# A change to a kernel

A Trainium2 kernel in Tile. Each change is traced through the code before it is run; then its result is given, and at the end why.

## The inputs

The reference program's inputs, by name, type and shape:

~~~text
L0_attn_x: float32 [16, 512, 128]
L0_attn_W_DKV: float32 [128, 32]
L0_attn_W_UK: float32 [32, 128]
L0_attn_W_UV: float32 [32, 128]
L0_attn_W_UQ: float32 [128, 128]
L0_attn_W_O: float32 [128, 128]
L0_ffn_wqkv: float32 [2, 128, 1536]
L0_ffn_q_scale: float32 [2, 64]
L0_ffn_k_scale: float32 [2, 64]
L0_ffn_wo: float32 [2, 512, 128]
L0_ffn_ln_g: float32 [2, 128]
L0_ffn_ln_b: float32 [2, 128]
L0_ffn_w1: float32 [2, 128, 682]
L0_ffn_b1: float32 [2, 682]
L0_ffn_w2: float32 [2, 341, 128]
L0_ffn_b2: float32 [2, 128]
L0_c: float32 [16, 128]
L0_wmod: float32 [128, 768]
~~~

## The kernel

This version passes the check below. Parts that the changes do not touch are left out, as marked.

~~~python
from contextlib import ExitStack
import concourse.bass as bass
import concourse.tile as tile
from concourse import bass_utils, mybir
from concourse.masks import make_identity
from concourse._compat import with_exitstack
F32 = mybir.dt.float32
I32 = mybir.dt.int32
F32R = mybir.dt.float32r
BF = mybir.dt.bfloat16
AF = mybir.ActivationFunctionType
ALU = mybir.AluOpType
AX = mybir.AxisListType
PSUM = bass.MemoryType.PSUM
DRAM = bass.MemoryType.DRAM
NEG = -1.0e30
EPS = 1.0e-5
PT0, PT1, PT2 = (3, 3, 2)
TB, TF, TV = (-3.3, (1.02, 1.4, 2.1), 0.84)
TO = (2.3, 1.75)
TA = (-8.0, -7.4, -7.0, -6.6, -6.0, -5.8, -5.4)
TX, TG, TS = (-12.0, -6.0, (-4.5, -3.3))
TD = (6.6, 7.7, 7.9, 8.5, 9.5, 9.9, 10.3, 11.1)
TDM = (6.6, 7.7, 7.9, 8.5, 10.3, 10.7, 11.1, 12.0)
TDL = (5.2, 6.3, 6.4, 6.9, 7.7, 8.1, 8.5, 9.0)
LP, LV = (0.019, 1.192)
LQ = (0.0, 0.01, 0.02, 1.6)
LN = (0.563, 0.62, 1.3, 1.62, 2.62)
LE = tuple(-0.4 + 0.1 * i for i in range(8))
LC = (-0.58, -0.5, -0.57, -0.48, 0.05, 0.45, 1.3, 1.31, 1.75, 1.76)
LW = (2.53, 2.54, 2.55, 2.56)
T0, T1 = (0.0, -1.0)
LP0, LP1 = (-3.063, 0.706)
MT = (-3.0, -1.044, -0.081, 0.079, 0.264, 0.82, 0.69, 1.583, 0.71, 0.968, 1.97, 2.863)
EARLY, LS = 14, (0.3, 0.9, 2.0)
MTL = (-8.0, -6.5)
UA, UC, UM = (8.3, 8.033, 6.3)
GA, GM, GL = (0.037, 2.139, 0.75)
FB = (2, 2, 2, 2, 3, 6, 5, 4)
BK = (3, 2, 2)
EC = (0, 0, 0, 0, 0, 0, 0, 0, 0, 0, 0, 0, 0)
class Plan:
    def __init__(self):
        self.steps = []
    def due(self, t, steps, dt=0.0):
        for i, f in enumerate(steps):
            self.steps.append((t + i * dt, len(self.steps), f))
    def run(self):
        for _, _, f in sorted(self.steps, key=lambda x: x[:2]):
            f()
def lazy(make, n):
    made = []
    def step(i):
        def f():
            if not made:
                made.append(make())
                assert len(made[0]) == n
            made[0][i]()
        return f
    return [step(i) for i in range(n)]
@with_exitstack
def kernel_body(
    ctx: ExitStack,
    tc: tile.TileContext,
    x: bass.AP,
    w_dkv: bass.AP,
    w_uk: bass.AP,
    w_uv: bass.AP,
    w_uq: bass.AP,
    w_o: bass.AP,
    wqkv: bass.AP,
    q_scale: bass.AP,
    k_scale: bass.AP,
    wo: bass.AP,
    ln_g: bass.AP,
    ln_b: bass.AP,
    w1: bass.AP,
    b1: bass.AP,
    w2: bass.AP,
    b2: bass.AP,
    c: bass.AP,
    wmod: bass.AP,
    rope: bass.AP,
    out: bass.AP,
):
    nc = tc.nc
    B, T, D = x.shape
    assert T == 512 and D == 128
    DEPTH = wqkv.shape[0]
    NL = w_dkv.shape[1]
    NH, HD = 16, 8
    LH, LD = 8, 64
    INNER = LH * LD
    HID = w2.shape[1]
    NB = T // 128
    ASC = 1.0 / (HD ** 0.5)
    QKS = 8.0
    const = ctx.enter_context(tc.tile_pool(name="const", bufs=1))
    dram = ctx.enter_context(tc.tile_pool(name="dram", bufs=1, space=DRAM))
    psum = ctx.enter_context(tc.tile_pool(name="ps", bufs=1, space=PSUM))
    pair_stack = ctx.enter_context(ExitStack())
    pairs = pair_stack.enter_context(tc.tile_pool(name="pw", bufs=1, space=PSUM))
    later = {}
    turn = {}
    pending = {}
    def bank(tag, bufs):
        where = psum if tag == "m" else later["ps"]
        return where.tile([128, 512], F32, tag=tag, bufs=bufs, name=f"ps_{tag}")
    def two_banks():
        return pairs.tile([128, 2, 512], F32, tag="w", bufs=3, name="ps_w")
    def third(tag):
        i = turn[tag] = (turn.get(tag, -1) + 1) % 3
        if i == 2:
            return bank("x", 1)
        if tag == "e":
            for f in list(pending.values()):
                f()
            return later["e"][:, i, :]
        return bank(tag, BK[2])
    def copy(i, dst, src):
        (nc.scalar.copy, nc.vector.tensor_copy, nc.gpsimd.tensor_copy)[EC[i]](dst, src)
    def ps_s():
        return bank("s", BK[0])
    EXP_SET = "natural_log_exp_and_others"
    table = {"exp": None, "gelu": None}
    def act(kind, *a, **k):
        other = table["gelu" if kind == "exp" else "exp"]
        if kind == "exp" and table["set"] != "exp":
            pre = nc.scalar.preload_act_table_set(EXP_SET)
            if other is not None:
                after(pre, other)
            table["pre"] = pre
        table["set"] = kind
        ins = nc.scalar.activation(*a, **k)
        if kind == "exp":
            after(ins, table["pre"])
        elif other is not None:
            after(ins, other)
        table[kind] = ins
        return ins
    def after(ins, first):
        tc.add_manual_dep(
            ins.ins,
            first.ins.name,
            mybir.DependencyInfo(mybir.DependencyClass.NoSync, mybir.DependencyReason.DATA),
            reason="table set",
        )
    table["set"] = None
    strict = {"on": False}
    def matmul(*a, **k):
        ins = nc.tensor.matmul(*a, **k)
        return tc.keep_in_program_order(ins) if strict["on"] else ins
    def transpose(*a):
        ins = nc.tensor.transpose(*a)
        return tc.keep_in_program_order(ins) if strict["on"] else ins
    def in_order(f):
        def g():
            strict["on"] = True
            f()
            strict["on"] = False
        return g
    def rsqrt_steps(pool, v, shape, tag, eng, bufs=2):
        y = pool.tile(shape, F32, tag=tag + "y", bufs=bufs, name=tag + "y")
        t = pool.tile(shape, F32, tag=tag + "t", bufs=2, name=tag + "t")
        def s0():
            act("exp", t, v, AF.Ln)
            act("exp", y, t, AF.Exp, scale=-0.5)
        def s1():
            eng.tensor_tensor(t, y, y, ALU.mult)
        def s2():
            eng.scalar_tensor_tensor(t, t, -0.5, v, ALU.mult, ALU.mult)
        def s3():
            eng.scalar_tensor_tensor(y, t, 1.5, y, ALU.add, ALU.mult)
        def s2p():
            eng.tensor_tensor(t, t, v, ALU.mult)
            eng.tensor_scalar(t, t, -0.5, 1.5, ALU.mult, ALU.add)
        def s3p():
            eng.tensor_tensor(y, y, t, ALU.mult)
        return y, [s0, s1] + ([s2p, s3p] if eng is nc.gpsimd else [s2, s3])
    ident = const.tile([128, 128], F32, name="ident")
    make_identity(nc, ident)
    identb = const.tile([128, 128], BF, name="identb")
    nc.vector.tensor_copy(identb, ident)
    idm = const.tile([128, 2, 128], BF, name="idm")
    maskd = const.tile([128, 2, 128], BF, name="maskd")
    nc.gpsimd.memset(idm, 0.0)
    nc.gpsimd.memset(maskd, 0.0)
    for half in range(2):
        for a in range(2):
            v = idm[64 * half : 64 * half + 64, a, :]
            nc.gpsimd.affine_select(
                v, v, pattern=[[-1, 128]], compare_op=ALU.not_equal, fill=1.0, base=64 * a, channel_multiplier=1
            )
            v = maskd[64 * half : 64 * half + 64, a, :]
            nc.gpsimd.affine_select(
                v, v, pattern=[[-1, 128]], compare_op=ALU.is_ge, fill=NEG, base=64 * a, channel_multiplier=1
            )
    masks = []
    for first in (False, True):
        m = const.tile([128, 128], BF, name=f"maskl{int(first)}")
        nc.gpsimd.memset(m, 0.0)
        for half in range(2):
            mh = m[64 * half : 64 * half + 64]
            nc.gpsimd.affine_select(
                mh, mh, pattern=[[1, 128]], compare_op=ALU.is_ge, fill=-NEG, base=0, channel_multiplier=-1
            )
            nc.gpsimd.affine_select(
                mh, mh, pattern=[[-1, 128]], compare_op=ALU.is_ge, fill=-NEG, base=64, channel_multiplier=1
            )
        if first:
            nc.gpsimd.memset(m[0:64, 0:64], -NEG)
        masks.append(m)
    ones = const.tile([128, 128], F32, name="ones")
    nc.gpsimd.memset(ones, 1.0 / D)
    ys = const.tile([128, B, T + 1], F32, name="ys")
    nc.vector.memset(ys[64:128, :, 0:1], 0.0)
    mod = const.tile([128, 5, B], F32, name="mod")
    x1d = dram.tile([B * NB, 128, D], F32, name="x1d")
    wts = ctx.enter_context(tc.tile_pool(name="wts", bufs=1))
    weights = [{} for _ in range(DEPTH)]
    def load(other=False, **k):
        if other:
            return nc.scalar.dma_start(**k)
        return tc.keep_in_program_order(nc.sync.dma_start(**k))
    def split(src, shape, name):
        hi = wts.tile(shape, F32R, tag=name + "h", name=name + "h")
        lo = wts.tile(shape, F32R, tag=name + "l", name=name + "l")
        tc.keep_in_program_order(nc.scalar.copy(hi, src))
        tc.keep_in_program_order(nc.gpsimd.tensor_tensor(lo, src, hi.bitcast(F32), ALU.subtract))
        return hi, lo
    def stage(shape):
        t = wts.tile([128, 3 * INNER], F32, tag="stage", name="stage")
        n = 1
        for k in shape[1:]:
            n *= k
        v = t[:, :n]
        return v if len(shape) == 2 else v.rearrange("p (a b) -> p a b", a=shape[1])
    def weights_attn(l):
        W = weights[l]
        st_ = {}
        def f1():
            st_["t"] = stage([128, 3 * INNER])
            load(out=st_["t"], in_=wqkv[l])
        def g1():
            W["qkv"] = split(st_["t"], [128, 3 * INNER], "wq")
        def f2():
            st_["t"] = stage([128, 4, D])
            load(out=st_["t"], in_=wo[l].rearrange("(c p) d -> p c d", p=128))
        def g2():
            W["o"] = split(st_["t"], [128, 4, D], "wo")
        def f3():
            qk = st_["qk"] = wts.tile([128, 2, LD], F32, tag="qks", name="qks")
            load(out=qk[:, 0, :], in_=q_scale[l].unsqueeze(0).to_broadcast([128, LD]))
            load(out=qk[:, 1, :], in_=k_scale[l].unsqueeze(0).to_broadcast([128, LD]))
            rp = st_["t"] = stage([128, NB, 4 * LD]).rearrange("p n (j d) -> p n j d", j=4)
            load(out=rp, in_=rope.rearrange("n p j d -> p n j d"))
        def g3():
            k_ = st_["qk"][:, 1, :]
            tc.keep_in_program_order(nc.gpsimd.tensor_scalar(k_, k_, -QKS, None, ALU.mult))
            tab = W["tab"] = wts.tile([128, NB, 4, LD], F32, tag="tab", name="tab")
            for j in range(4):
                tc.keep_in_program_order(
                    nc.gpsimd.tensor_tensor(
                        tab[:, :, j, :],
                        st_["t"][:, :, j, :],
                        st_["qk"][:, j // 2, :].unsqueeze(1).to_broadcast([128, NB, LD]),
                        ALU.mult,
                    )
                )
        return [f1, g1, f2, g2, f3, g3]
    def weights_mlp(l):
        W = weights[l]
        st_ = {}
        def f1():
            lg = wts.tile([128, 2], F32, tag="lg", name="lg")
            load(out=lg[:, 0:1], in_=ln_g[l].unsqueeze(1))
            load(out=lg[:, 1:2], in_=ln_b[l].unsqueeze(1))
            bb = W["b"] = wts.tile([128, 7], F32, tag="bb", name="bb")
# ... lines 279 to 305 left out
        def f2():
            t = stage([128, 3, D])
            nc.gpsimd.memset(t, 0.0)
            st_["2"] = t
            for i, (o, n) in enumerate(HC):
                load(out=t[:n, i, :], in_=w2[l, o : o + n, :])
        def g2():
            W["2"] = split(st_["2"], [128, 3, D], "w2")
        return [f1, g1, f2, g2]
    tl_stack, at_stack = ctx.enter_context(ExitStack()), ctx.enter_context(ExitStack())
    tl = tl_stack.enter_context(tc.tile_pool(name="tl", bufs=1))
    at = at_stack.enter_context(tc.tile_pool(name="at", bufs=1, side="right"))
    wqp = at.tile([128, D], F32, name="wqp")
    wkp = at.tile([128, D], F32, name="wkp")
    wvp = at.tile([128, D], F32, name="wvp")
    wo_a = tl.tile([128, D], F32, name="wo_a")
    gad = dram.tile([B, D], F32, name="gad")
    gates = {}
    def load_gates(i):
        t = gates[i] = tl.tile([128, 2 * D], F32, tag="gab", bufs=2, name="gab")
        load(out=t, in_=gad[2 * i : 2 * i + 2].rearrange("b d -> (b d)").unsqueeze(0).to_broadcast([128, 2 * D]))
    prep_stack = ExitStack()
    pp = prep_stack.enter_context(tc.tile_pool(name="prep", bufs=1))
    c_sb = pp.tile([B, D], F32, name="c_sb")
    wm = stage([128, 6 * D])
    wd = pp.tile([128, NL], F32, name="wd")
    wuk = pp.tile([NL, D], F32, name="wuk")
    wuv = pp.tile([NL, D], F32, name="wuv")
    wuq = pp.tile([128, D], F32, name="wuq")
    def prep_loads():
        nc.scalar.dma_start(out=wm, in_=wmod)
        nc.scalar.dma_start(out=wuq, in_=w_uq)
        nc.sync.dma_start(out=wd, in_=w_dkv)
        nc.scalar.dma_start(out=wuk, in_=w_uk)
        nc.sync.dma_start(out=wuv, in_=w_uv)
        nc.scalar.dma_start(out=wo_a, in_=w_o)
    scT = pp.tile([128, B], F32, name="scT")
    def prep_silu():
        e = pp.tile([B, D], F32, name="e")
        act("exp", e, c_sb, AF.Exp, scale=-1.0)
        nc.vector.tensor_scalar(e, e, 1.0, None, ALU.add)
        nc.vector.reciprocal(e, e)
        nc.vector.tensor_tensor(e, e, c_sb, ALU.mult)
        p = bank("m", BK[2])
        nc.tensor.transpose(p[:, :B], e, ident[:B, :B])
        nc.vector.tensor_copy(scT, p[:, :B])
# ... lines 352 to 364 left out
    def prep_q():
        nc.vector.tensor_copy(
            wqp.rearrange("p (d h) -> p d h", h=NH), wuq.rearrange("p (h d) -> p d h", h=NH)
        )
    def prep_k():
        p = bank("m", BK[2])
        nc.tensor.transpose(p[:NL, :128], wd, ident)
        wdT = pp.tile([NL, 128], F32, name="wdT")
        nc.vector.tensor_copy(wdT, p[:NL, :128])
        p = bank("m", BK[2])
        nc.tensor.matmul(p[:, 0:128], lhsT=wdT, rhs=wuk, start=True, stop=True)
        nc.tensor.matmul(p[:, 128:256], lhsT=wdT, rhs=wuv, start=True, stop=True)
        nc.vector.tensor_copy(
            wkp.rearrange("p (d h) -> p d h", h=NH), p[:, 0:128].rearrange("p (h d) -> p d h", h=NH)
        )
        nc.scalar.copy(wvp, p[:, 128:256])
    def clamp(dst, src, tmp):
        nc.vector.tensor_scalar(tmp, src, 0.0, 2.0, ALU.is_ge, ALU.mult)
        nc.vector.scalar_tensor_tensor(dst, src, -1.0, src, ALU.mult, ALU.max)
        nc.vector.tensor_scalar(dst, dst, 0.25, None, ALU.max)
        nc.vector.scalar_tensor_tensor(dst, tmp, -1.0, dst, ALU.add, ALU.mult)
    def prep_gates():
        gt = pp.tile([128, B], F32, name="gt")
        gs = pp.tile([128, B], F32, name="gs")
# ... lines 389 to 392 left out
        ga = pp.tile([B, D], F32, name="ga")
        g0 = pp.tile([B, D], F32, name="g0")
        g1 = pp.tile([B, D], F32, name="g1")
# ... lines 396 to 398 left out
    NS = 4
# ... lines 400 to 402 left out
    def new_stack(i):
        q_ = at.tile([128, NH // 4, T], BF, name=f"qst{i}")
        k_ = at.tile([128, NH // 4, T], BF, name=f"kst{i}")
        for par in range(2):
            nc.sync.dma_start(
                out=k_[64 * par + R0 : 64 * par + R1], in_=minus.unsqueeze(1).to_broadcast([2, NH // 4, T])
            )
        qst.append(q_)
        kst.append(k_)
    def new_vau(i):
        v_ = at.tile([128, NB, NH * 9 + 24], F32, name=f"vau{i}")
        nc.gpsimd.memset(v_, 1.0)
        vau.append(v_)
    st = {}
    def load_x(b):
        t = tl.tile([128, NB, D], F32, tag="xt", bufs=6, name="xt")
        load(out=t, in_=x[b].rearrange("(n p) d -> p n d", p=128))
        st[b] = {"x": t}
    def lnorm(src, dst, pool=False):
        s6 = tl.tile([128, NB, 6], F32, tag="s6", bufs=2, name="s6")
        mv = tl.tile([128, NB, 2], F32, tag="mv", bufs=2, name="mv")
        ve = tl.tile([128, NB], F32, tag="ve", bufs=2, name="ve")
# ... lines 425 to 442 left out
    def stage_a(b):
        s = st[b]
        def a1():
            s["xn"] = tl.tile([128, NB, D], F32, tag="xn", bufs=2, name="xn")
            lnorm(s["x"], s["xn"], False)
        def a2():
            p = bank("m", BK[2])
            for n in range(NB):
                nc.tensor.transpose(p[:, n * 128 : (n + 1) * 128], s["xn"][:, n, :], ident)
            h = at.tile([128, T], F32, tag="hT", bufs=2, name="hT")
            nc.scalar.activation(h, p, AF.Identity, scale=mod[:, 0, b : b + 1], bias=mod[:, 1, b : b + 1])
            s["h"] = h
        def proj(w, key):
            def f():
                p = bank("m", BK[2])
                nc.tensor.matmul(p, lhsT=w, rhs=s["h"], start=True, stop=True)
                sp = at.tile([128, 3, T], BF, tag=key, bufs=2, name=key)
                rest = nc.vector if b == 0 else nc.gpsimd
                r = at.tile([128, T], F32, tag="spl", bufs=2, name="spl")
                copy(0, sp[:, 0, :], p)
                nc.vector.tensor_tensor(r, p, sp[:, 0, :], ALU.subtract)
                copy(1, sp[:, 1, :], r)
                rest.tensor_tensor(sp[:, 2, :], r, sp[:, 1, :], ALU.subtract)
                s[key] = sp
            return f
        def put(key):
            def f():
                sp = s[key]
                d = dram.tile([6, HD, NH, T], BF, tag=key + "d", bufs=3, name=key + "d")
                for o, n, part in ((0, 3, 0), (3, 2, 1), (5, 1, 2)):
                    src = sp[:, 0:n] if key == "kd" else sp[:, part : part + 1].to_broadcast([128, n, T])
                    load(b == 0 and key == "kd", out=d[o : o + n].rearrange("s d h t -> (d h) s t"), in_=src)
                s[key] = d
            return f
# ... lines 477 to 492 left out
    def load_stack(i):
        b, half = divmod(i, 2)
        for par in range(2):
            rows = slice(64 * par, 64 * par + R0)
            hs = slice(8 * par + 4 * half, 8 * par + 4 * half + 4)
            for st_, key in ((qst, "qd"), (kst, "kd")):
                load(b == 0 and key == "kd", out=st_[i % NS][rows], in_=st[b][key][:, :, hs, :].rearrange("s d h t -> (s d) h t"))
    def stacks(u):
        j = 2 * (u % 2)
        return (t[u // 2 % NS][:, j : j + 2] for t in (qst, kst))
    def stage_b(u):
# ... lines 504 to 527 left out
        def mmax(dst, src):
            nc.vector.tensor_reduce(dst, src, AX.X, ALU.max)
        def b3(hp):
            def f():
                if hp == 0:
                    s["mx", g] = at.tile([128, NB, 4], F32, tag="mx", bufs=2, name="mx")
                p = two_banks()
                for par in range(2):
                    mm(p, 0, hp, par, 3)
                mmax(s["mx", g][:, 3, hp::2], p)
            return f
        def b20(hp):
            def f():
                p = two_banks()
                for par in range(2):
                    mm(p, 0, hp, par, 2)
                for par in range(2):
                    mm(p, 384, hp, par, 0)
                mx = s["mx", g]
                mmax(mx[:, 2, hp::2], p[:, :, 0:384])
                mmax(mx[:, 0, hp::2], p[:, :, 384:512])
            return f
        def b1():
            p = two_banks()
            for hp in range(2):
                for par in range(2):
                    mm(p, 256 * hp, hp, par, 1)
            mmax(
                s["mx", g][:, 1, :].rearrange("p (r h) -> p r h", r=2),
                p.rearrange("p r (h k) -> p r h k", h=2),
            )
        def fin():
            mx = s["mx", g]
            nm = at.tile([128, NB, 4, 2], BF, tag="nm", bufs=2, name="nm")
            nc.gpsimd.tensor_copy(nm[:, :, :, 0], mx)
            nc.gpsimd.tensor_tensor(nm[:, :, :, 1], mx, nm[:, :, :, 0], ALU.subtract)
            s["nm", g] = nm
        def fin2():
            nm = s.pop(("nm", g))
            p = bank("m", BK[2])
            for n in range(NB):
                nc.tensor.matmul(
                    p[:8, n * 128 : (n + 1) * 128],
                    lhsT=nm[:, n].rearrange("p h s -> p (h s)"),
                    rhs=identb,
                    start=True,
                    stop=True,
                )
            nt = at.tile([8, T], BF, tag="nt", bufs=2, name="nt")
            copy(2, nt, p[:8, :])
            s["nt", g] = nt
        def fin3():
            nt = s.pop(("nt", g))
            for h in range(4):
                r0 = 64 * (h // 2) + R0
                load(out=qs[r0 : r0 + 2, h % 2, :], in_=nt[2 * h : 2 * h + 2, :])
        return [b3(0), b20(0), b1, b3(1), b20(1), fin, fin2, fin3]
    SEG = {0: (0, 0, 512), 1: (1, 0, 384), 3: (1, 384, 128), 2: (2, 0, 256)}
    def stage_c(u):
        b, g = divmod(u, 4)
        s = st[b]
        qs, ks = stacks(u)
        va = vau[b % 3]
        pts = {}
        def mm(p, off, kb, hp, par):
            r0 = 64 * par
            nc.tensor.matmul(
                p[:, par, off : off + T - 128 * kb],
                lhsT=ks[r0 : r0 + R1, hp, kb * 128 : (kb + 1) * 128],
                rhs=qs[r0 : r0 + R1, hp, kb * 128 : T],
                start=True,
                stop=True,
                skip_group_check=True,
            )
        def zero(v, n):
            nc.gpsimd.affine_select(
                v, v, pattern=[[0, n], [1, 128]], compare_op=ALU.is_ge, fill=0.0, base=0, channel_multiplier=-1
            )
        def c0(hp):
            def f():
                pt = at.tile([128, 2, 512], F32, tag="pt0", bufs=PT0, name="pt0")
                p = two_banks()
                for par in range(2):
                    mm(p, 0, 0, hp, par)
                    pts[2 * par + hp, 0] = pt[:, par, :]
                act("exp", pt, p, AF.Exp, scale=ASC)
                zero(pt[:, :, 0:128], 2)
            return f
        def c1(hp):
            def f():
                pt = at.tile([128, 2, 512], F32, tag="pt1", bufs=PT1, name="pt1")
                p = two_banks()
                for kb, off in ((1, 0), (3, 384)):
                    for par in range(2):
                        mm(p, off, kb, hp, par)
                for par in range(2):
                    pts[2 * par + hp, 1] = pt[:, par, :]
                act("exp", pt, p, AF.Exp, scale=ASC)
                for off in (0, 384):
                    zero(pt[:, :, off : off + 128], 2)
            return f
        def c2():
            pt = at.tile([128, 2, 2, 256], F32, tag="pt2", bufs=PT2, name="pt2")
            p = two_banks()
            for hp in range(2):
                for par in range(2):
                    mm(p, 256 * hp, 2, hp, par)
                    pts[2 * par + hp, 2] = pt[:, par, hp, :]
            act("exp", pt.rearrange("p r h k -> p r (h k)"), p, AF.Exp, scale=ASC)
            zero(pt.rearrange("p r h k -> p (r h) k")[:, :, 0:128], 4)
        def avk(kb):
            def f():
                if kb == 0:
                    pts["p"] = bank("m", BK[2])
                p = pts["p"]
                seg, off, n = SEG[kb]
                for hl in range(4):
                    h = 8 * (hl // 2) + 2 * g + hl % 2
                    mm_ = nc.tensor.matmul(
                        p[32 * hl : 32 * hl + 32, kb * 128 : T],
                        lhsT=va[:, kb, h * 9 : h * 9 + 32],
                        rhs=pts[hl, seg][:, off : off + n],
                        start=(kb == 0),
                        stop=(kb == 2),
                        skip_group_check=True,
                    )
                    if hl == 0:
                        tc.keep_in_program_order(mm_)
                if kb == 2:
                    if g % 2 == 0:
                        s["o"] = tl.tile([128, 2, T], F32, tag="o", bufs=2, name="o")
                    copy(3, s["o"][:, g % 2, :], p)
            return f
        def put():
            if g == 0:
                s["od"] = dram.tile([NH, HD + 1, T], F32, tag="od", bufs=2, name="od")
            if g % 2 == 0:
                return
            od = s["od"].rearrange("(r k j h) e t -> r k h e j t", r=2, k=2, j=2)
            for hl in range(4):
                load(out=od[hl // 2, g // 2, hl % 2], in_=s["o"][32 * hl : 32 * hl + HD + 1])
        return [c0(0), c0(1), c1(0), c1(1), c2] + [avk(kb) for kb in (0, 1, 3, 2)] + [put]
    def stage_d(b):
        s = st[b]
        def d1():
            s["ctx"] = tl.tile([128, T], F32, tag="ctx", bufs=2, name="ctx")
            s["rd"] = tl.tile([128, NH * T // 128], F32, tag="rd", bufs=2, name="rd")
            load(out=s["rd"], in_=s["od"][:, HD, :].rearrange("h (c t) -> h c t", c=8))
            load(out=s["ctx"], in_=s["od"][:, 0:HD, :])
        def d1r():
            tc.keep_in_program_order(nc.vector.reciprocal(s["rd"], s["rd"]))
            wog = s["wog"] = tl.tile([128, D], F32, tag="wog", bufs=2, name="wog")
            j = b % 2
            nc.gpsimd.tensor_tensor(wog, gates[b // 2][:, j * D : (j + 1) * D], wo_a, ALU.mult)
        def d1w():
            s["rdd"] = dram.tile([NH, T], F32, tag="rdd", bufs=2, name="rdd")
            load(out=s["rdd"].rearrange("h (c t) -> (h c) t", c=8), in_=s["rd"])
        def d1b():
            s["rb"] = tl.tile([128, T], F32, tag="rb", bufs=1, name="rb")
            load(out=s["rb"], in_=s["rdd"].unsqueeze(1).to_broadcast([NH, HD, T]))
        def d2():
            tc.keep_in_program_order(nc.gpsimd.tensor_tensor(s["ctx"], s["ctx"], s["rb"], ALU.mult))
            s["cT"] = s["ctx"]
        def d3():
            p = bank("m", BK[2])
            for n in range(NB):
                i_ = nc.tensor.matmul(
                    p[:, n * 128 : (n + 1) * 128],
                    lhsT=s["cT"][:, n * 128 : (n + 1) * 128],
                    rhs=s["wog"],
                    start=True,
                    stop=True,
                )
                if n == 0:
                    tc.keep_in_program_order(i_)
            xf = s["x"].rearrange("p n d -> p (n d)")
            nc.vector.tensor_tensor(xf, p, xf, ALU.add)
            s["xn2"] = tl.tile([128, NB, D], F32, tag="xn", bufs=2, name="xn2")
            lnorm(s["x"], s["xn2"], True)
        def d3w():
            load(out=x1d[b * NB : (b + 1) * NB].rearrange("n p d -> p n d"), in_=s["x"])
        def d4():
            p = bank("m", BK[2])
            for n in range(NB):
                nc.tensor.transpose(p[:, n * 128 : (n + 1) * 128], s["xn2"][:, n, :], ident)
            nc.scalar.activation(
                ys[0:64, b, 0:T], p[0:64], AF.Identity, scale=mod[0:64, 2, b : b + 1], bias=mod[0:64, 3, b : b + 1]
            )
            nc.scalar.activation(
                ys[64:128, b, 1 : T + 1],
                p[64:128],
                AF.Identity,
                scale=mod[64:128, 2, b : b + 1],
                bias=mod[64:128, 3, b : b + 1],
            )
            del st[b]
        return [d1, d1r, d1w, d1b, d2, d3, d3w, d4]
    HC = [(o, min(128, HID - o)) for o in range(0, HID, 128)]
    def mm3(p, wh, wl, mh, ml, start, stop):
        matmul(p, lhsT=wh, rhs=mh, start=start, stop=False)
        matmul(p, lhsT=wh, rhs=ml, start=False, stop=False)
        matmul(p, lhsT=wl, rhs=mh, start=False, stop=stop)
    pool = {}
    sl = {}
    FLAT = dict(zip(("hh", "hl", "sq", "t1", "t2", "r", "pr", "pT"), FB))
    FOUR = {"qT": ("wk", 2), "kT": ("wk", 2), "v1": ("wk", 2), "oh": ("wo", 1), "ol": ("wo", 1)}
    def flat(tag):
        return pool["wk"].tile([128, T], F32, tag=tag, bufs=FLAT[tag], name=tag)
    def four(tag):
        where, bufs = FOUR[tag]
        return pool[where].tile([128, 4, T], F32, tag=tag, bufs=bufs, name=tag)
    def small(tag, shape, bufs):
        return pool["wk"].tile(shape, F32, tag=tag, bufs=bufs, name=tag)
    def open_wk():
        at_stack.close()
        pair_stack.close()
        later["ps"] = ctx.enter_context(tc.tile_pool(name="pl", bufs=1, space=PSUM))
        later["e"] = later["ps"].tile([128, 2, 512], F32, name="ps_e")
        pool["wk"] = ctx.enter_context(tc.tile_pool(name="wk", bufs=1, side="right"))
    def open_wo():
        tl_stack.close()
        pool["wo"] = ctx.enter_context(tc.tile_pool(name="wo", bufs=1))
        pool["v2"] = []
        for i in range(2):
            v_ = pool["wo"].tile([128, NB, INNER], F32, name=f"v2_{i}")
            nc.gpsimd.memset(v_[0:64, 0, :], 0.0)
            pool["v2"].append(v_)
    def proj_steps(l, b):
        W = weights[l]
        s = sl[l, b] = {}
        y = ys[:, b, 0:T]
        def p0():
            hh = flat("hh").bitcast(F32R)
            hl = flat("hl").bitcast(F32R)
            copy(4, hh, y)
            nc.gpsimd.tensor_tensor(hl, y, hh.bitcast(F32), ALU.subtract)
            s["h"] = hh, hl
            s["q"] = four("qT")
            s["k"] = four("kT")
            s["v1"] = four("v1")
        def pair(n0):
            loc = {}
            def mm(n, j):
                cols = slice(n * 128, (n + 1) * 128)
                def f():
                    hh, hl = s["h"]
                    wqh, wql = W["qkv"]
                    p = ps_s()
                    wc = slice(j * INNER, (j + 1) * INNER)
                    matmul(p, lhsT=hh[:, cols], rhs=wqh[:, wc], start=True, stop=False)
                    matmul(p, lhsT=hh[:, cols], rhs=wql[:, wc], start=False, stop=False)
                    matmul(p, lhsT=hl[:, cols], rhs=wqh[:, wc], start=False, stop=True)
                    if j == 2:
                        copy(5, s["v1"][:, n, :], p)
                        return
                    if "ss" not in loc:
                        loc["ss"] = small("ss", [128, 2, 2, LH], 2)
                    pv = p.rearrange("p (h d) -> p h d", d=LD)
                    sq = flat("sq").rearrange("p (h d) -> p h d", d=LD)
                    nc.scalar.activation(sq, pv, AF.Square)
                    t1 = flat("t1").rearrange("p (h d) -> p h d", d=LD)
                    t2 = flat("t2").rearrange("p (h d) -> p h d", d=LD)
                    for k, t in enumerate((t1, t2)):
                        nc.vector.tensor_tensor(
                            t,
                            pv,
                            W["tab"][:, n, 2 * j + k, :].unsqueeze(1).to_broadcast([128, LH, LD]),
                            ALU.mult,
                        )
                    nc.vector.tensor_reduce(loc["ss"][:, n - n0, j, :], sq, AX.X, ALU.add)
                    r = flat("r").rearrange("p (h d) -> p h d", d=LD)
                    nc.gpsimd.tensor_tensor(
                        r.rearrange("p h (x d) -> p h x d", x=2),
                        t1.rearrange("p h (x d) -> p h x d", x=2),
                        t2.rearrange("p h (x d) -> p h x d", x=2)[:, :, ::-1, :],
                        ALU.add,
                    )
                    loc["r", n, j] = r
                return f
            def norm():
                ss = loc["ss"]
                nc.gpsimd.tensor_scalar(ss, ss, 1.0e-24, None, ALU.max)
                rk, nwt = rsqrt_steps(pool["wk"], ss, [128, 2, 2, LH], "rk", nc.gpsimd, 5)
                for f in nwt:
                    f()
                for n in (n0, n0 + 1):
                    s["rq", n] = rk[:, n - n0, 0, :]
                loc["rk"] = rk
            def kn(n):
                def f():
                    r = loc["r", n, 1]
                    nc.gpsimd.tensor_tensor(
                        r, r, loc["rk"][:, n - n0, 1, :].unsqueeze(2).to_broadcast([128, LH, LD]), ALU.mult
                    )
                return f
            def tr(n, j):
                def f():
                    p = third("m")
                    r = loc.pop(("r", n, j)).rearrange("p h d -> p (h d)")
                    for hp in range(4):
                        transpose(
                            p[:, hp * 128 : (hp + 1) * 128], r[:, hp * 128 : (hp + 1) * 128], ident
                        )
                    copy(
                        6 + j,
                        s["qk"[j]][:, :, n * 128 : (n + 1) * 128],
                        p.rearrange("p (c t) -> p c t", c=4),
                    )
                return f
            steps = []
            for n in (n0, n0 + 1):
                steps += [mm(n, 0), mm(n, 1), mm(n, 2), tr(n, 0)]
            return steps + [norm, kn(n0), kn(n0 + 1), tr(n0, 1), tr(n0 + 1, 1)]
        def shift_v():
            nc.sync.dma_start(out=pool["v2"][b % 2][64:128], in_=s["v1"][0:64])
            nc.sync.dma_start(out=pool["v2"][b % 2][0:64, 1:NB], in_=s["v1"][64:128, 0 : NB - 1])
        steps = [p0]
        for n in range(0, NB, 2):
            steps += pair(n)
        return steps + [shift_v]
    def chunk_steps(l, b, cc):
        s = sl[l, b]
        loc = {}
        q0 = 128 * cc
        mk = masks[int(cc == 0)]
        def s0(half):
            def f():
                pending[l, b, cc, half] = s1(half)
                for hp in (2 * half + 1, 2 * half):
                    for w in range(2):
                        k0 = q0 + 64 * w - 64
                        parts = [(0, k0, 128)] if k0 >= 0 else [(0, 0, 64), (64, 0, 64)]
                        for par in range(2):
                            r0 = 64 * par
                            for o, kk, n in parts:
                                matmul(
                                    later["e"][64 * w : 64 * w + 64, par, hp * 128 + o : hp * 128 + o + n],
                                    lhsT=s["q"][r0 : r0 + 64, hp, q0 + 64 * w : q0 + 64 * w + 64],
                                    rhs=s["k"][r0 : r0 + 64, hp, kk : kk + n],
                                    start=True,
                                    stop=True,
                                    skip_group_check=True,
                                )
            return f
        def s1(half):
            def f():
                if pending.pop((l, b, cc, half), None) is None:
                    return
                m = small("m", [128, 4], 6)
                den = small("den", [128, 4], 6)
                pr = flat("pr").rearrange("p (h k) -> p h k", h=4)
                for i in range(4):
                    hp, par = 2 * half + i // 2, i % 2
                    nc.vector.tensor_tensor_reduce(
                        pr[:, i, :],
                        later["e"][:, par, hp * 128 : (hp + 1) * 128],
                        mk,
                        s["rq", cc][:, 2 * hp + par : 2 * hp + par + 1],
                        3.0e38,
                        ALU.add,
                        ALU.min,
                        m[:, i : i + 1],
                    )
                loc[half] = pr, den, m
            return f
        def ex(half, i):
            def f():
                pr, den, m = loc[half]
                act(
                    "exp",
                    pr[:, i, :],
                    pr[:, i, :],
                    AF.Exp,
                    scale=-1.0,
                    bias=m[:, i : i + 1],
                    accum_out=den[:, i : i + 1],
                )
            return f
        def nrm(half):
            def f():
                pr, den, _ = loc[half]
                nc.vector.reciprocal(den, den)
                nc.gpsimd.tensor_tensor(pr, pr, den.unsqueeze(2).to_broadcast([128, 4, 128]), ALU.mult)
            return f
        def s2(half):
            def f():
                p = third("m")
                for i in range(4):
                    transpose(p[:, i * 128 : (i + 1) * 128], loc[half][0][:, i, :], ident)
                pT = flat("pT").rearrange("p (h q) -> p h q", h=4)
                copy(8 + half, pT.rearrange("p h q -> p (h q)"), p)
                loc["pT", half] = pT
            return f
        def s3(half):
            def f():
                if half == 0:
                    if cc == 0:
                        s["oh"] = four("oh").bitcast(F32R)
                        s["ol"] = four("ol").bitcast(F32R)
                    loc["p"] = third("m")
                p = loc["p"]
                for i in range(2):
                    hp = 2 * half + i
                    for w in range(2):
                        v = pool["v2"][b % 2] if w == 0 else s["v1"]
                        for par in range(2):
                            h = 2 * hp + par
                            matmul(
                                p[64 * par : 64 * par + 64, hp * 128 + 64 * w : hp * 128 + 64 * w + 64],
                                lhsT=v[:, cc, h * LD : (h + 1) * LD],
                                rhs=loc["pT", half][:, 2 * i + par, 64 * w : 64 * w + 64],
                                start=True,
                                stop=True,
                                skip_group_check=True,
                            )
                if half == 1:
                    pv = p.rearrange("p (c t) -> p c t", c=4)
                    oh = s["oh"][:, :, q0 : q0 + 128]
                    copy(10, oh, pv)
                    nc.vector.tensor_tensor(s["ol"][:, :, q0 : q0 + 128], pv, oh.bitcast(F32), ALU.subtract)
            return f
        exps = [ex(half, i) for half in range(2) for i in range(4)]
        return exps + [s0(0), s1(0), s0(1), s1(1), nrm(0), nrm(1), s2(0), s2(1), s3(0), s3(1)]
    def out_steps(l, b):
        s = sl[l, b]
        loc = {}
        def f(hp):
            def g():
                if hp == 0:
                    loc["p"] = third("m")
                p = loc["p"]
                woh, wol = weights[l]["o"]
                mm3(p, woh[:, hp, :], wol[:, hp, :], s["oh"][:, hp, :], s["ol"][:, hp, :], hp == 0, hp == 3)
                if hp == 3:
                    for r0, o in ((0, 0), (64, 1)):
                        v = ys[r0 : r0 + 64, b, o : o + T]
                        nc.vector.tensor_tensor(v, p[r0 : r0 + 64], v, ALU.add)
                    del sl[l, b]
            return g
        return [f(hp) for hp in range(4)]
    z_ = {}
    rsd = [dram.tile([B, T], F32, name=f"rsd{l}") for l in range(DEPTH)]
    mvs = {}
    roots = {}
    def put_roots(l, b, p):
        rs = roots.pop((l, b))
        transpose(p[: 2 * NB, 0:128], rs.rearrange("p i n -> p (i n)"), ident)
        t = small("rst", [2 * NB, 128], 1)
        nc.vector.tensor_copy(t, p[: 2 * NB, 0:128])
        nc.sync.dma_start(out=rsd[l][b : b + 2].rearrange("b (n t) -> (b n) t", n=NB), in_=t)
    def variance(l, b, p):
        if b % 2 == 0:
            mvs[l, b] = small("lmv", [128, 2, NB, 2], 2)
        mv = mvs[l, b - b % 2][:, b % 2]
        for n in range(NB):
            transpose(p[:, n * 128 : (n + 1) * 128], ys[:, b, n * 128 : (n + 1) * 128], ident)
        s6 = small("ms6", [128, NB, 6], 2)
        for n in range(NB):
            nc.vector.bn_stats(s6[:, n, :], p[:, n * 128 : (n + 1) * 128])
        for n in range(NB):
            nc.vector.bn_aggr(mv[:, n, :], s6[:, n, :])
    def stat_steps(l, b):
        def f1():
            variance(l, b, third("m"))
        def f2():
            if b % 2 == 0:
                return
            ve = small("lve", [128, 2, NB], 2)
            nc.gpsimd.tensor_scalar(ve, mvs.pop((l, b - 1))[:, :, :, 1], EPS, None, ALU.add)
            rs, nwt = rsqrt_steps(pool["wk"], ve, [128, 2, NB], "ls", nc.gpsimd, 2)
            for f in nwt:
                f()
            roots[l, b - 1] = rs
        def f3():
            if b % 2 == 1:
                put_roots(l, b - 1, third("m"))
        return [f1, f2, f3]
    def mlp_steps(l, b):
        last = l == DEPTH - 1
        W = weights[l]
# ... lines 1008 to 1027 left out
        def f0p():
            if b >= EARLY and b % 2 == 0:
                put_roots(l, b, third("e"))
        def f1():
            s["rs"] = flat("hh")
            nc.sync.dma_start(out=s["rs"], in_=rsd[l][b].unsqueeze(0).to_broadcast([128, T]))
        def f2():
            z = flat("r")
            nc.vector.tensor_tensor(z, ys[:, b, 0:T], s["rs"], ALU.mult)
            zh = flat("t1").bitcast(F32R)
            zl = flat("t2").bitcast(F32R)
            copy(11, zh, z)
            nc.vector.tensor_tensor(zl, z, zh.bitcast(F32), ALU.subtract)
            s["zT"] = zh, zl
        def gate(i):
            def f():
                zh, zl = s["zT"]
                p = ps_s()
                mm3(p, W["1"][0][:, 3 + i, :], W["1"][1][:, 3 + i, :], zh, zl, True, True)
                g = flat("pT")
                act("gelu", g, p, AF.Gelu, bias=W["b"][:, 3 + i : 4 + i])
                s["g", i] = g
            return f
        def up(i):
            def f():
                zh, zl = s["zT"]
                p = ps_s() if b < 2 else third("e")
                mm3(p, W["1"][0][:, i, :], W["1"][1][:, i, :], zh, zl, True, True)
                u = flat("pr")
                nc.vector.scalar_tensor_tensor(u, p, W["b"][:, i : i + 1], s["g", i], ALU.add, ALU.mult)
                if i == 0:
                    s["u"] = four("qT").bitcast(F32R), four("kT").bitcast(F32R)
                uh, ul = (t[:, i, :] for t in s["u"])
                copy(12, uh, u)
                nc.gpsimd.tensor_tensor(ul, u, uh.bitcast(F32), ALU.subtract)
# ... lines 1063 to 1084 left out
        def f5():
            gy = flat("hl")
            for r0, o in ((0, 0), (64, 1)):
                nc.scalar.activation(
# ... lines 1089 to 1094 left out
            for n in range(NB):
                transpose(p[:, n * 128 : (n + 1) * 128], gy[:, n * 128 : (n + 1) * 128], ident)
            ot = flat("sq")
            nc.vector.tensor_tensor(ot, p, s["x1"], ALU.add)
            nc.sync.dma_start(
# ... lines 1100 to 1109 left out
    minus = pp.tile([2, T], BF, name="minus")
# ... lines 1111 to 1115 left out
    NU = 4 * B
# ... lines 1117 to 1136 left out
    for u in range(NU):
        bs = lazy(lambda u=u: stage_b(u), 8)
        due(UA * (u + TB), bs[:5], 0.2 * UA)
        for t, f in zip(TF, bs[5:]):
            due(UA * (u + TB + t), [f])
        cs = lazy(lambda u=u: stage_c(u), 10)
# ... lines 1143 to 1145 left out
    for b in range(B):
        if b >= 1:
            for t, f in zip(TA, lazy(lambda b=b: stage_a(b), 7)):
                due(UA * (4 * b + t), [f])
            for i, t in enumerate(TS):
# ... lines 1151 to 1153 left out
        if b >= 2:
            due(UA * (4 * b + TX), [lambda b=b: load_x(b)])
        for t, f in zip({B - 2: TDM, B - 1: TDL}.get(b, TD), lazy(lambda b=b: stage_d(b), 8)):
            due(UA * (4 * b + t), [f])
    due(UA * min(12, NU), weights_attn(0), 1.5 * UA)
# ... lines 1159 to 1162 left out
    for l in range(DEPTH):
        last = l == DEPTH - 1
        t0 = start - LP0 * UC
        def put(t, f):
            due(t0 + UC * t, [in_order(f) if T0 <= t < 4 * B + T1 else f])
        for b in range(B):
            steps = lazy(lambda l=l, b=b: proj_steps(l, b), 2 + 13 * (NB // 2))
            first, step = (LP0, LP1) if b == 0 else (4 * (b - 1) + LP, 1.0)
            put(first - (0.0 if b == 0 else 0.5), steps[0])
            for j in range(NB // 2):
                ps = steps[1 + 13 * j : 14 + 13 * j]
                for i in range(2):
                    for t, f in zip(LQ, ps[4 * i : 4 * i + 4]):
                        put(first + step * (2 * j + i) + t, f)
                for t, f in zip(LN, ps[8:]):
                    put(first + step * (2 * j + 1) + t, f)
            put(first + step * 3 + LV, steps[-1])
            for cc in range(NB):
                for t, f in zip(LE + LC, lazy(lambda l=l, b=b, cc=cc: chunk_steps(l, b, cc), 18)):
                    put(4 * b + cc + t, f)
            for t, f in zip(LW, lazy(lambda l=l, b=b: out_steps(l, b), 4)):
                put(4 * b + 3 + t, f)
            if b < EARLY:
                for t, f in zip(LS, lazy(lambda l=l, b=b: stat_steps(l, b), 3)):
                    put(4 * b + 3 + LW[-1] + t, f)
        due(t0 + 8 * UC, weights_mlp(l), 2 * UC)
        freed = t0 + UC * (4 * (B - 1) + 3 + LW[-1] + 0.17)
        t1 = max(t0 + 4 * B * UC + GM, freed - UM * (B - 2 + MTL[0]) + 0.1)
        for b in range(B):
            for t, f in zip(MTL + MT, lazy(lambda l=l, b=b: mlp_steps(l, b), 13 + int(last))):
                due(t1 + UM * (b + t), [f])
        if not last:
            due(freed, weights_attn(l + 1), UM)
        start = max(t1 + UM * B + GL, freed + 0.1)
    plan.run()
_INS = [
# ... lines 1199 to 1219 left out
def kernel(**inputs):
# ... lines 1221 to 1228 left out
    for name, a in feed:
        a = _np.ascontiguousarray(a)
        arrays[f"in_{name}_dram"] = a
        args.append(nc.dram_tensor(f"in_{name}_dram", a.shape, _mybir.dt.from_np(a.dtype), kind="ExternalInput").ap())
    shape = inputs["L0_attn_x"].shape
    args.append(nc.dram_tensor("out_0_dram", tuple(shape), _mybir.dt.float32, kind="ExternalOutput").ap())
# ... lines 1235 to 1239 left out
~~~

## The check

Each version is built for the chip and then run in the instruction-level simulator with its race detector on. The run must end, and the outputs must be finite and agree with the reference within bounds. A version can fail by a data race, a semaphore race, a deadlock, NaN or inf, wrong values, a read of memory that it has not written, or a refusal by the build. The simulator fills memory that was never written with NaN and refuses most reads of bytes that still belong to an earlier tile. Tile gives a tile its slot at its first write; tiles of one tag take their slots in the order in which the code first writes them, while other ready work may be reordered; a deadlock over slots is found when the kernel is built. The race detector takes semaphore waits and drains, with what follows from them, as order. Queue order serves between TensorE's matmuls and transposes, except in the row-tile case below; on another engine it does not order a compute instruction's write after an earlier compute instruction's read, whatever the distance. It also counts as data races, when nothing orders them, two engines on one PSUM bank and 32-partition quadrant, reads included; two matmuls from different row tiles of one tiling mode into one bank and quadrant; and two Pool instructions in which different Q7 cores both read or both write the same 16 partitions, the cores being counted from each operand's start partition. A wait on an engine's compute instruction covers its earlier compute instructions. Most reads of SBUF or PSUM bytes last written under another tensor's name are refused, padding included.

## Change 1, to the kernel above

~~~diff
--- before.py
+++ after.py
@@ -24,10 +24,10 @@
 TDM = (6.6, 7.7, 7.9, 8.5, 10.3, 10.7, 11.1, 12.0)
 TDL = (5.2, 6.3, 6.4, 6.9, 7.7, 8.1, 8.5, 9.0)
 LP, LV = (0.019, 1.192)
-LQ = (0.0, 0.01, 0.02, 1.6)
-LN = (0.563, 0.62, 1.3, 1.62, 2.62)
-LE = tuple(-0.4 + 0.1 * i for i in range(8))
-LC = (-0.58, -0.5, -0.57, -0.48, 0.05, 0.45, 1.3, 1.31, 1.75, 1.76)
+LQ = (0.0, 0.01, 0.02, 1.4)
+LN = (0.563, 0.62, 1.3, 2.29, 3.29)
+LE = tuple(-0.3 + 0.1 * i for i in range(8))
+LC = (-0.40, -0.35, -0.39, -0.33, 0.15, 0.55, 1.3, 1.31, 1.75, 1.76)
 LW = (2.53, 2.54, 2.55, 2.56)
 T0, T1 = (0.0, -1.0)
 LP0, LP1 = (-3.063, 0.706)
@@ -36,7 +36,7 @@
 MTL = (-8.0, -6.5)
 UA, UC, UM = (8.3, 8.033, 6.3)
 GA, GM, GL = (0.037, 2.139, 0.75)
-FB = (2, 2, 2, 2, 3, 6, 5, 4)
+FB = (2, 2, 2, 2, 3, 2, 4, 5, 4)
 BK = (3, 2, 2)
 EC = (0, 0, 0, 0, 0, 0, 0, 0, 0, 0, 0, 0, 0)
 class Plan:
@@ -729,7 +729,7 @@
         matmul(p, lhsT=wl, rhs=mh, start=False, stop=stop)
     pool = {}
     sl = {}
-    FLAT = dict(zip(("hh", "hl", "sq", "t1", "t2", "r", "pr", "pT"), FB))
+    FLAT = dict(zip(("hh", "hl", "sq", "t1", "t2", "rq", "r", "pr", "pT"), FB))
     FOUR = {"qT": ("wk", 2), "kT": ("wk", 2), "v1": ("wk", 2), "oh": ("wo", 1), "ol": ("wo", 1)}
     def flat(tag):
         return pool["wk"].tile([128, T], F32, tag=tag, bufs=FLAT[tag], name=tag)
@@ -795,7 +795,7 @@
                             ALU.mult,
                         )
                     nc.vector.tensor_reduce(loc["ss"][:, n - n0, j, :], sq, AX.X, ALU.add)
-                    r = flat("r").rearrange("p (h d) -> p h d", d=LD)
+                    r = flat(("rq", "r")[j]).rearrange("p (h d) -> p h d", d=LD)
                     nc.gpsimd.tensor_tensor(
                         r.rearrange("p h (x d) -> p h x d", x=2),
                         t1.rearrange("p h (x d) -> p h x d", x=2),
~~~

### Trace

1. Hunks in order.
   - `LQ`: last value 1.6 becomes 1.4, which is the time of `tr(n, 0)`. `LN`: the last two values 1.62, 2.62 become 2.29, 3.29, the times of `tr(n0, 1)` and `tr(n0 + 1, 1)`. `LE`: the eight exponentials start at -0.3 instead of -0.4. `LC`: `s0`, `s1`, `nrm` are moved. These touch the order in which `kT`, `qT`, `later["e"]`, `pr`, `m` and `den` are written and read.
   - `FB`: nine counts instead of eight; "r" falls from 6 to 4 and a 2 is inserted before it.
   - `FLAT`: tag "rq" is inserted between "t2" and "r".
   - `mm`: the `r` tile comes from "rq" when j is 0 and from "r" when j is 1.

2. Pool tags and space. `dict(zip((...), FB))` pairs hh 2, hl 2, sq 2, t1 2, t2 3, rq 2, r 4, pr 5, pT 4. The old sum is 2+2+2+2+3+6+5+4 = 26 and the new one is also 26, each tile being [128, 512] fp32. So `wk` keeps its size. Does "rq" meet another tag? `s["rq", n]` is a key of a dict and not a tag; the rsqrt tiles are "rky" and "rkt". In `mm`, `if j == 2: ... return` comes before the index `("rq", "r")[j]`, so only 0 and 1 reach it. The name closes.

3. Times of one projection with b >= 1. `first` is 4(b-1)+0.019 and `step` is 1.0. Relative to `first`: `mm(0, ·)` at 0, 0.01, 0.02; `tr(0,0)` at 1.4; `mm(1, ·)` from 1.0; `tr(1,0)` at 2.4; `norm` at 1.563; `kn(0)` at 1.62; `kn(1)` at 2.3; `tr(0,1)` at 1+2.29 = 3.29; `tr(1,1)` at 4.29. The second pair is 2.0 later: `tr(2,1)` at 5.29, `tr(3,1)` at 6.29.

4. Can the slots of "rq" block, with two buffers? The third tile is written at 2.0, after `tr(0,0)` at 1.4 released the first. The fourth is written at 3.0, after `tr(1,0)` at 2.4. For b = 0, `first` is -3.063 and `step` is 0.706: the third is written at -3.063+1.412 = -1.651 and `tr(0,0)` runs at -1.663, so it is earlier by 0.012. The fourth is at -0.945 against `tr(1,0)` at -0.957. For b = 1 the next ones are at 0.019 and 1.019, against `tr(2,0)` at -0.251 and `tr(3,0)` at 0.455. No write is emitted ahead of the release it needs.

5. The slots of "r", with four buffers. With b >= 1 the fifth tile is written at 4.01 and `tr(0,1)` is at 3.29; the sixth at 5.01 and `tr(1,1)` at 4.29. From b = 0 into b = 1: the fifth at 0.029 against `tr(0,1)` at -3.063+0.706+2.29 = -0.067; the sixth at 1.029 against `tr(1,1)` at 0.933; the seventh at 2.029 against `tr(2,1)` at 1.345. This closes within the projections. `z = flat("r")` in `f2` of the MLP also takes this tag; part of `mlp_steps` is left out, so its overlap is not fully traced.

6. Order inside a chunk. `chunk_steps` returns the eight exponentials, then `s0(0), s1(0), s0(1), s1(1), nrm(0), nrm(1), ...`. With `LC` that gives `s0(0)` -0.40, `s0(1)` -0.39, `s1(0)` -0.35, `s1(1)` -0.33. The exponentials of half 0 are at -0.3 to 0.0 and those of half 1 at 0.1 to 0.4. `nrm(0)` at 0.15 follows its four, and `nrm(1)` at 0.55 follows its four. `loc[half]` must be set before `ex`. The line for that, `loc[half] = pr, den, m`, runs in `s1` at -0.35 or -0.33, before -0.3. The next chunk's `s0(0)` comes at 0.60, after both `s1` have read `later["e"]`. Closed.

7. The readers of `kT` for b >= 1. `s0` reads `rhs=s["k"][r0 : r0 + 64, hp, kk : kk + n]`. Its chunk starts at 4b+cc, which is `first` + 3.981 + cc, so `s0(0)` is at 3.581, 4.581, 5.581, 6.581. Chunk 0 reads k columns 0 to 127, written by `tr(0,1)` at 3.29. Chunk 1 with w = 0 reads from column 64 and with w = 1 up to column 255, so it needs `tr(1,1)` at 4.29. Chunks 2 and 3 need 5.29 and 6.29. Every write is 0.29 ahead, so the shift of `LN` is covered here.

8. The same for b = 0, where `first, step = (LP0, LP1)`. The transposes of k come at `first + step * (2 * j + 1) + t`: `tr(0,1)` at -3.063+0.706+2.29 = -0.067, `tr(1,1)` at 0.933, `tr(2,1)` at 1.345, `tr(3,1)` at 2.345. Chunk cc of b = 0 is put at cc + t, so `s0(0)` runs at -0.40, 0.60, 1.60, 2.60. Is k block 0 written before chunk 0 reads it? The read is at -0.40 and the write at -0.067, so it is not. Chunk 1 reads at 0.60 what `tr(1,1)` writes at 0.933; that is late too. Chunks 2 and 3 are in order.

9. Check of that count against the old constants. With 1.62 and 2.62 the transposes were at -0.737 and 0.263, and `s0(0)` at -0.58 and 0.42. Both writes came first. So the old values were in order by about 0.16, and the new ones are out of order by 0.33. The start of `b = 0` is compressed by `LP1` = 0.706, and the fixed 0.67 added to `LN` is not offset by moving `LC` only 0.18 later.

10. Could something else write the block or restore the order? `Plan.run` sorts by time and then by sequence number, and `put` only scales by `UC` and adds `t0`, so order in t is the order of the code. `in_order` merely pins the matmuls and transposes of the steps it wraps to that order. `p0` does `s["k"] = four("kT")`, which only makes the tile. The printed write to k is the `copy(6 + j, ...)` in `tr` with j = 1, through `s["qk"[j]]`, which is `s["k"]`; it is untouched by the change. For layer 0 and b = 0 no earlier step writes this tile: it is new, and its first write comes after the read. A dependency on a later write would be a write after the read, not a wait for it.

11. The q side of the same matmul: `tr(0,0)` at -1.663 is ahead of -0.40, and `tr(1,0)` at -0.957 is ahead of 0.60. `s["rq", cc]` comes from `norm` at -1.794 and -0.382, ahead of `s1(0)` at -0.35 for chunk 0 and 1.65 for chunk 2. `shift_v` at 0.247 precedes `s3` at 1.75. So the only broken input is k.

12. Weighing. The read of `kT` by chunk 0 of b = 0 ahead of any write is certain on every schedule, since code order defines the dependency and the tile has no slot or data yet. It is met at the first chunk of the first layer. Any NaN in the scores would only follow from it, and slot pressure in the MLP stays merely possible. The forecast is a read of memory that was never written, with chunk 1 of the same batch repeating it.

Verdict before the run: it reads memory that it has not written, or goes out of bounds (chance of passing: 4 in 100).

### Result

The version read memory that it had not written, or went out of bounds.

~~~text
RuntimeError: Attempt to read data for sbuf tensor kT_10726 (id: 947) accessed memory that's potentially conflicting with
  - qst2_183 (line 404, id: 33)
~~~

## Trying a fix

Step 8 of the trace already found this: kT for b = 0 is read by `s0(0)` at -0.40 and 0.60, but `tr(0,1)` and `tr(1,1)` write it at -0.067 and 0.933. The message's kT_10726 (id 947) is read while its bytes still belong to qst2_183 (id 33). The last two `LN` values need an earlier pair for b = 0.

~~~diff
--- before.py
+++ after.py
@@ -27,4 +27,5 @@
 LQ = (0.0, 0.01, 0.02, 1.4)
 LN = (0.563, 0.62, 1.3, 2.29, 3.29)
+LN0 = LN[:3] + (1.62, 2.62)
 LE = tuple(-0.3 + 0.1 * i for i in range(8))
 LC = (-0.40, -0.35, -0.39, -0.33, 0.15, 0.55, 1.3, 1.31, 1.75, 1.76)
@@ -1175,5 +1176,5 @@
                     for t, f in zip(LQ, ps[4 * i : 4 * i + 4]):
                         put(first + step * (2 * j + i) + t, f)
-                for t, f in zip(LN, ps[8:]):
+                for t, f in zip(LN if b else LN0, ps[8:]):
                     put(first + step * (2 * j + 1) + t, f)
             put(first + step * 3 + LV, steps[-1])
~~~

For b = 0 the k transposes run at -0.737, 0.263, 0.675 and 1.675, ahead of the reads at -0.40, 0.60, 1.60 and 2.60, and after `kn` at -1.737, -1.057, -0.325 and 0.355. Slots of "r" are released earlier than before, "rq" keeps its order, and no space is added. The remaining risk lies in the left-out MLP steps and in a race or a slot wait that the first fault hid. Chance of passing: 86 in 100.

The patched version passed the check.

The run confirms that the patched order passes; it was not run on a chip. The patch cures the fault: in the code, both late key blocks of batch 0 are again written before their readers, so Tile makes the reads wait for those writes. It gives up the later key transposes for batch 0 in each layer, a part of the change; later batches keep 2.29 and 3.29. The printed code shows no other place to mend.

## Why change 1 failed

A dependency runs from a write to the reads that the code traces after it. A write that comes later in the code is not waited for, and a first use of a `kT` slot then finds bytes that still count as an earlier tile's, which the check refuses.

In the passing kernel the offsets 1.62 and 2.62 put the key transposes of batch 0 before the `s0` reads of the same blocks.

On a chip the scores would use leftover bytes and be wrong (not run); the code settles that.

The trace in hindsight. Step 8 decided it, and step 9 set the old margin of about 0.16 against the new shortfall of 0.33.

The result fits step 10's point that nothing had written this tile earlier. Step 8's second late block, for chunk 1, is in order too in the patched version: 0.263 before 0.60. Step 5 left the MLP's use of "r" open because part of `mlp_steps` is left out; the patched version passed with four buffers there. The patched run supports step 10's reading of the copy to k: with only the key transposes of batch 0 moved earlier, the read of `kT` is no longer refused.

To carry over. When a software schedule shifts a producer by a fixed offset, recompute producer against consumer for the first batch separately if it has its own start and stride, as `LP0, LP1` do here; the steady batches can be in order while it is not.
